# A change to a kernel

A Trainium2 kernel in raw Bass for eight cores. Each change is traced through the code before it is run; then its result is given, and at the end why.

## The inputs

From the reference program:

~~~python
kernel_name = 'mk_adj_preln_d2_adj_r2_82af00'
~~~

The reference program's inputs, by name, type and shape, before any split over the cores:

~~~text
x: float32 [4096, 64]
adj: int32 [4096, 4096]
L0_gnn_W: float32 [64, 64]
L0_gnn_a: float32 [128, 1]
L1_gnn_Qw: float32 [64, 512]
L1_gnn_Qb: float32 [512]
L1_gnn_Kw: float32 [64, 512]
L1_gnn_Kb: float32 [512]
L1_gnn_Vw: float32 [64, 512]
L1_gnn_Vb: float32 [512]
L1_gnn_a: float32 [8, 1024, 8]
L1_gnn_Pw: float32 [512, 64]
L1_gnn_Pb: float32 [64]
~~~

## The kernel

This version passes the check below. Parts that the changes do not touch are left out, as marked.

~~~python
import math
from contextlib import ExitStack
import concourse.bass as bass
from concourse import mybir
def graph_attention_share(nc, x, adj, W0, a0, QKV, a1, Pw, Pb, out):
    f32 = mybir.dt.float32
    bf16 = mybir.dt.bfloat16
    i8 = mybir.dt.int8
    i32 = mybir.dt.int32
    ALU = mybir.AluOpType
    ACT = mybir.ActivationFunctionType
    AX = mybir.AxisListType
    P, NT, F = x.shape
    N = NT * P
    NI, NG, _, G8, CH = adj.shape
    IB = CH // P
# ... lines 17 to 19 left out
    KC = a1.shape[2]
    CL = KC + 1
    KH = CL * H
# ... lines 23 to 28 left out
    RS, PN, TS = 7, 3, 8
    CH2 = 2 * CH
    IB2 = 2 * IB
# ... lines 32 to 34 left out
    SLOPE = 0.2
# ... lines 36 to 40 left out
    EARLY = 4
    JE = EARLY * IB
    ROWS = (13, 8, 18)
    MERGE = 8
    TURNS = (2, 5, 0, 1, 3, 4)
# ... lines 46 to 52 stand in the diff
    with ctx:
        def sem(name):
            return ctx.enter_context(nc.semaphore(name))
        def sb(scope, name, shape, dt):
            return scope.enter_context(nc.sbuf_tensor(name, shape, dt))
        identF = sb(ctx, "identF", [P, P], f32)
        onesF = sb(ctx, "onesF", [P, 1], f32)
        ones_row = sb(ctx, "ones_row", [1, P], f32)
        classneg = sb(ctx, "classneg", [P, CL], f32)
        halfneg = sb(ctx, "halfneg", [P, 1], f32)
# ... lines 63 to 71 left out
        dd = bt
        xs = sb(ctx, "xs", [P, NT, F], f32)
        h0 = sb(ctx, "h0", [P, NT, F], f32)
        sq1 = sb(ctx, "sq1", [P, IB2, F], f32)
# ... lines 76 to 82 stand in the diff
        d0e = sb(ctx, "d0e", [P, NT], f32)
        rd = sb(ctx, "rd", [P, NT], f32)
        sd = sb(ctx, "sd", [P, NT, 2], f32)
        dm = sb(ctx, "dm", [P, 2], f32)
        dtop = sb(ctx, "dtop", [1, 1], f32)
        whmean = sb(ctx, "whmean", [P, F], f32)
        fin0 = sb(ctx, "fin0", [P, IB2, F], f32)
        den0 = sb(ctx, "den0", [P, 3, IB2], f32)
# ... lines 91 to 110 left out
        h0T = hT
# ... lines 112 to 117 left out
        W0e = sb(l0, "W0e", [P, NT, F], f32)
# ... lines 119 to 167 left out
        ps = ctx.enter_context(nc.psum_tensor("ps", [P, 8, CH], f32))
        ld_x = [sem("ld_x0"), sem("ld_x1")]
        ld_w0, ld_w1, ld_pb, consts = sem("ld_w0"), sem("ld_w1"), sem("ld_pb"), sem("consts")
        vstep, fstep, old_scaled = sem("vstep"), sem("fstep"), sem("old_scaled")
        pool_id, ident = sem("pool_id"), sem("ident")
# ... lines 173 to 181 stand in the diff
                                                sem("rd_made"))
        rrow_ps, rrow_z, rrow_done = sem("rrow_ps"), sem("rrow_z"), sem("rrow_done")
        raw_ld = [sem(f"raw_ld{s}") for s in range(RS)]
        cast_done, t0_made, t0_used, den_used = sem("cast_done"), sem("t0_made"), sem("t0_used"), sem("den_used")
        sq_made, flag_in, flag_tr, flag_sum, flag_done = (sem("sq_made"), sem("flag_in"), sem("flag_tr"),
                                                          sem("flag_sum"), sem("flag_done"))
        a0_sb, a0_tr, rec_ready, h_ready = sem("a0_sb"), sem("a0_tr"), sem("rec_ready"), sem("h_ready")
        elu_neg, elu_exp, x_made, x1_kept = sem("elu_neg"), sem("elu_exp"), sem("x_made"), sem("x1_kept")
        wT_ps, wT_sb, s_ps, s_sb = sem("wT_ps"), sem("wT_sb"), sem("s_ps"), sem("s_sb")
        dup_ps, dup_sb, pb_done = sem("dup_ps"), sem("dup_sb"), sem("pb_done")
        t_ps, t_sb, own_ps, own_sb, s_st = sem("t_ps"), sem("t_sb"), sem("own_ps"), sem("own_sb"), sem("s_st")
        bmE_in, bmE_tr, bmE_rep, bmE_ps = sem("bmE_in"), sem("bmE_tr"), sem("bmE_rep"), sem("bmE_ps")
        bm_in, bm_tr, bm_rep, bm_ps = sem("bm_in"), sem("bm_tr"), sem("bm_rep"), sem("bm_ps")
        r_ld = [sem("r_ld0"), sem("r_ld1")]
        r_ready, tab_in, tab_exp = sem("r_ready"), sem("tab_in"), sem("tab_exp")
        abs_done, mask_made, w_staged, t_made, pe_quad = (sem("abs_done"), sem("mask_made"), sem("w_staged"),
                                                          sem("t_made"), sem("pe_quad"))
        acc_ev, acc_tr, accT_done = sem("acc_ev"), sem("acc_tr"), sem("accT_done")
        ab_arg, ab_done, merged, out_st = sem("ab_arg"), sem("ab_done"), sem("merged"), sem("out_st")
        fab_made, old_p, old_s = sem("fab_made"), sem("old_p"), sem("old_s")
        scaled, new_s, total_ps = sem("scaled"), sem("new_s"), sem("total_ps")
        den_done, den_tr, den_got, proj_ps = sem("den_done"), sem("den_tr"), sem("den_got"), sem("proj_ps")
# ... lines 204 to 226 left out
        def unit(u):
            p, g, half = u // (2 * NG1), u // 2 % NG1, u % 2
# ... lines 229 to 234 left out
        def _(sp):
            sp.dma_start(xs[:, 0:NT // 2, :], x[:, 0:NT // 2, :]).then_inc(ld_x[0], 16)
            sp.dma_start(xs[:, NT // 2:NT, :], x[:, NT // 2:NT, :]).then_inc(ld_x[1], 16)
            for t in range(2):
                sp.dma_start(w0b[t * F:(t + 1) * F, t, 0:F], W0).then_inc(ld_w0, 16)
            sp.dma_start(a0s[:, :], a0).then_inc(ld_w0, 16)
            for u in range(NU1):
# ... lines 242 to 250 left out
                c, g, _ = unit(u)
# ... lines 252 to 263 left out
            def program(kvals):
                segs = segments(kvals)
                for g in range(2, len(segs)):
                    S, _, end = segs[g - 2]
# ... lines 268 to 274 left out
        def _(pool):
            nc.gpsimd.memset(identF[:, :], 0.0).then_inc(pool_id, 1)
            pool.wait_ge(pool_id, 1)
            nc.gpsimd.affine_select(out=identF[:, :], in_=identF[:, :], compare_op=ALU.not_equal, fill=1.0, base=0,
                                    pattern=[[-1, P]], channel_multiplier=1).then_inc(ident, 1)
            def program(kvals):
                segs = segments(kvals)
                pool.wait_ge(merged, 4 * (len(segs) - 2))
                for Q, (h0, h1) in enumerate(((0, OLD_P[0]), OLD_P)):
                    pool.wait_ge(fab_made, Q + 1)
                    nc.gpsimd.tensor_tensor(
                        O[:, :, h0:h1, :], O[:, :, h0:h1, :],
# ... lines 287 to 293 stand in the diff
                act.wait_ge(ln_cen, run + 1)
                nc.scalar.activation(sq0[:, t0:t1, :] if run < 2 else sq1[:, 0:t1 - t0, :], h0[:, t0:t1, :], ACT.Square)\
                    .then_inc(ln_sq, 1)
            def cast(u):
# ... lines 298 to 300 left out
                nc.scalar.activation(pos[:, u // 2 % PN, :, u % 2 * CH:(u % 2 + 1) * CH], raw[:, u % RS, :, :], ACT.Relu)\
                    .then_inc(cast_done, 1)
            def rows_half(p, half):
                r = r0[:, p % 2, half * CH:(half + 1) * CH]
                act.wait_ge(rrow_ps, 2 * p + half if p > 0 else 1)
                if p > 0:
                    act.wait_ge(t0_made, (p - 1) * NT)
                nc.scalar.activation(r, ps[:, 2 if p > 0 else 5, :], ACT.Relu, bias=dm[:, 1:2]).then_inc(rrow_z, 1)
            def rows_exp(p):
                act.wait_ge(rrow_z, 2 * p + 2)
# ... lines 311 to 326 stand in the diff
            h0_transposed(3)
            cast(0)
            cast(1)
            act.wait_ge(dshift, 1)
            nc.scalar.activation(th0[:, :], d0[:, :], ACT.Exp, scale=1.0 - SLOPE).then_inc(dexp, 1)
            nc.scalar.activation(d0e[:, :], d0[:, :], ACT.Exp, scale=SLOPE).then_inc(dexp, 1)
# ... lines 333 to 336 left out
            def weights_qk():
                act.wait_ge(wT_ps, 1)
                for dst, bank in ((qT, 3), (kT, 4)):
                    nc.scalar.activation(dst[:, :, :], ps[:, bank, 0:DC * (F + 1)].rearrange("p (c f) -> p c f", f=F + 1),
                                         ACT.Copy).then_inc(wT_sb, 1)
            def weights_v():
                act.wait_ge(wT_ps, 2)
                for hh in range(2):
                    nc.scalar.activation(vT[:, 4 * hh:4 * hh + 4, :],
                                         ps[0:F, 5 + hh, 0:4 * (F + 1)].rearrange("p (h f) -> p h f", f=F + 1),
                                         ACT.Copy).then_inc(wT_sb, 1)
            def weights_s():
                act.wait_ge(s_ps, 1)
                nc.scalar.activation(ss[:, :, :], ps[0:F, 7, 0:2 * KHV].rearrange("p (t c) -> p t c", c=KHV), ACT.Copy)\
                    .then_inc(s_sb, 1)
                nc.scalar.activation(brow[:, :], ps[0:1, 7, 2 * KHV:3 * KHV + F], ACT.Copy).then_inc(s_sb, 1)
                act.wait_ge(s_ps, 2)
                act.wait_ge(consts, CONSTS)
                for p0 in (0, F):
                    nc.scalar.activation(Wb[p0:p0 + F, :, p0:p0 + F],
                                         ps[p0:p0 + F, 3, 0:H // 2 * F].rearrange("p (h f) -> p h f", f=F), ACT.Copy)\
                        .then_inc(s_sb, 1)
            junk = bt[:, :, :].rearrange("p t c -> p (t c)")
            def squares(g):
                act.wait_ge(code_v, 2 * g + 2)
                if g >= 1:
                    act.wait_ge(sq_made, g)
                nc.scalar.activation(junk.bitcast(bf16)[:, 0:G8 * CH],
                                     code[:, g * G8:(g + 1) * G8, :].rearrange("p t i -> p (t i)"), ACT.Square, bias=halfneg[:, :], accum_out=flagsq[:, g:g + 1]).then_inc(sq_made, 1)
# ... lines 366 to 377 stand in the diff
                    half = slice(t * F, (t + 1) * F)
                    for m, dst in enumerate((sa, sbm)):
                        nc.scalar.activation(dst[half, t, 0:KHV], ps[half, 6, m * KHV:(m + 1) * KHV], ACT.Copy)\
                            .then_inc(dup_sb, 1)
                nc.scalar.activation(cb[:, 0:KHV], ps[:, 6, 2 * KHV:3 * KHV], ACT.Copy).then_inc(dup_sb, 1)
            def sums_out(q):
# ... lines 384 to 386 left out
                for m, bank in ((1, 3 * (q % 2) + 1), (0, 3 * (q % 2))):
                    if m == 0:
                        act.wait_ge(t0_used, (q + 1) * NJ)
                    nc.scalar.activation(A0s[:, m, :], ps[:, bank, :], ACT.Copy).then_inc(a0_sb, 1)
            def pair_elu(q):
                t0, t1 = q * IB2, (q + 1) * IB2
                act.wait_ge(h_ready, q + 1)
                nc.scalar.activation(sq1[:, :, :], h0[:, t0:t1, :], ACT.Relu, scale=-1.0).then_inc(elu_neg, 1)
                act.wait_ge(elu_neg, q + 1)
                nc.scalar.activation(sq1[:, :, :], sq1[:, :, :], ACT.Exp, scale=-1.0).then_inc(elu_exp, 1)
            def pair_square(q):
                ln_square(q + 2, q * IB2, (q + 1) * IB2)
                if q == 0:
                    act.wait_ge(x_made, 1)
                    nc.scalar.activation(x1[:, :, :], xs[:, 0:IB, :], ACT.Copy).then_inc(x1_kept, 1)
            def pair_hT(q):
                act.wait_ge(hT_ps, LN0 + q + 1)
                nc.scalar.activation(hT[:, q * IB:(q + 1) * IB, :], ps[:, 6, :]
                                     .rearrange("p (q i) -> p q i", i=P), ACT.Copy).then_inc(hT_sb, 1)
            def t_out(c):
                act.wait_ge(t_ps, c + 1)
                act.wait_ge(sq_made, NG)
                nc.scalar.activation(bt[:, c * IB:(c + 1) * IB, :],
                                     ps[:, 7, 0:IB * KH].rearrange("p (t c) -> p t c", c=KH), ACT.Copy).then_inc(t_sb, 1)
            def own_out():
                act.wait_ge(own_ps, 1)
                nc.scalar.activation(sT[:, :], ps[0:KH, 6, :], ACT.Copy).then_inc(own_sb, 1)
                nc.scalar.activation(LL[:, :, :], ps[:, 7, 0:IB * KH].rearrange("p (t c) -> p t c", c=KH),
                                     ACT.Copy).then_inc(own_sb, 1)
            SQUARES_AT = {(0, 4): 0, (1, 1): 1, (1, 2): 2, (2, 1): 3}
            for u in range(2 * PN, NU1):
                p, g, half = (u // 2 - PN) // NG1, (u // 2 - PN) % NG1, u % 2
                if half == 0:
                    if p == 0 and g == 0:
                        weights_qk()
# ... lines 422 to 429 stand in the diff
                    if p == 2 and g == 4:
                        t_out(1)
                    if p < NP - 1 and g == 3:
                        rows_half(p + 1, 0)
# ... lines 434 to 457 left out
            def program(kvals):
# ... lines 459 to 466 left out
                def rows(g, h0=0, h1=H):
                    act.wait_ge(r_ld[g % 2], 16 * (g // 2 + 1))
                    S = segs[g][0]
                    for h in range(h0, h1):
                        bias = bmnE[:, h:h + 1] if g == 0 else bmn[:, S * H + h:S * H + h + 1]
                        nc.scalar.activation(R[g % 2][:, h, :], R[g % 2][:, h, :], ACT.Exp, bias=bias,
                                             scale=-(1.0 - SLOPE)).then_inc(r_ready, 1)
# ... lines 474 to 485 left out
                def stage(S, jt, heads=range(H)):
                    num = S * NT + jt
                    u = num % US
                    for h in heads:
                        if h % 4 == 0 and num >= US:
                            act.wait_ge(pe_quad, (num - US) * NQ + h // 4 + 1)
                        w = nc.scalar.activation(Ws[:, u, h, :], h0[:, jt, :], ACT.Copy,
                                                 scale=dd[:, jt, S * H + h:S * H + h + 1])
                        if h % 4 == 3:
                            w.then_inc(w_staged, 1)
                def evacuate(g, b):
# ... lines 497 to 504 left out
                    nc.scalar.activation(accS[:, b, :], ps[:, b, :], ACT.Copy).then_inc(acc_ev, 1)
                def transposed(g, b, turn):
# ... lines 507 to 509 left out
                    if b % 3 == 2:
                        if g >= 2:
                            act.wait_ge(scaled, g)
                        nc.scalar.activation(
                            (den if g == 0 else denT)[:, :].rearrange("p (b h) -> p b h", h=H)[:, :, 4 * Q:4 * Q + 4],
                            tr.rearrange("p b (h r) -> p b h r", r=32)[:, :, :, 0], ACT.Copy).then_inc(accT_done, 1)
# ... lines 516 to 518 left out
                    if g == 0:
                        nc.scalar.activation(O[:, :, h:h + 2, :], src, ACT.Copy).then_inc(accT_done, 1)
# ... lines 521 to 523 left out
                    for i in range(IB):
                        for e in range(2):
                            w = nc.scalar.activation(accT[:, i, h + e, :], src[:, i, e, :], ACT.Copy,
                                                     scale=ab[:, 1, i * H + h + e:i * H + h + e + 1])
                    w.then_inc(accT_done, 1)
                def old_sums(g, h):
# ... lines 530 to 532 left out
                    for i in range(IB):
                        w = nc.scalar.activation(O[:, i, h, :], O[:, i, h, :], ACT.Copy,
                                                 scale=ab[:, 0, i * H + h:i * H + h + 1])
# ... lines 536 to 565 left out
                for g, (S, j0, j1) in enumerate(segs):
# ... lines 567 to 569 left out
                    for jt in range(j0, j1):
# ... lines 571 to 592 left out
                        if g < last_seg and at in (ROWS[min(g, 2)] + 1, ROWS[min(g, 2)] + 2):
                            half = at - ROWS[min(g, 2)] - 1
# ... lines 595 to 605 left out
                for h in range(OLD_P[1], H):
                    for b in range(IB):
                        nc.scalar.activation(O[:, b, h, :], O[:, b, h, :], ACT.Copy,
                                             scale=fab[:, 0, b * H + h:b * H + h + 1]).then_inc(old_s, 1)
            both_paths(act, program)
        @block.vector
        def _(dve):
            link = Chain(dve, vstep)
            def ln_step(n, t0, t1, run, square=False):
# ... lines 615 to 627 left out
                elif n == 2:
                    if square:
                        dve.wait_ge(ln_cen, run + 1)
                        link(nc.vector.tensor_tensor(D, C, C, ALU.mult))
                    else:
                        dve.wait_ge(ln_sq, run + 1)
                    link.mark(nc.vector.tensor_reduce(s, D, AX.X, ALU.add))
                elif n == 3:
                    link.mark(nc.vector.tensor_scalar(v, s, 1.0 / F, EPS, ALU.mult, ALU.add))
                elif n == 4:
                    link.mark(nc.vector.tensor_scalar(rr.bitcast(i32), v.bitcast(i32), 1, None, ALU.logical_shift_right))
                elif n == 5:
                    link.mark(nc.vector.tensor_scalar(rr.bitcast(i32), rr.bitcast(i32), -1.0, RSQRT, ALU.mult, ALU.add))
                elif n < LN_LAST and n % 3 == 0:
                    link.mark(nc.vector.scalar_tensor_tensor(out=t, in0=rr, scalar=-0.5, in1=rr, op0=ALU.mult,
                                                             op1=ALU.mult))
                elif n < LN_LAST and n % 3 == 1:
                    link.mark(nc.vector.tensor_tensor(t, t, v, ALU.mult))
                elif n < LN_LAST:
                    step = nc.vector.scalar_tensor_tensor(out=rr, in0=t, scalar=1.5, in1=rr, op0=ALU.add, op1=ALU.mult)
                    if n == LN_LAST - 1 and run < 2:
                        step.then_inc(rr_made, 1)
                    else:
                        link.mark(step)
                elif n == LN_LAST:
                    dve.wait_ge(ln_cen, run + 1)
                    nc.vector.scalar_tensor_tensor(out=C, in0=C, scalar=0.0, in1=wide(rr), op0=ALU.max, op1=ALU.mult)\
                        .then_inc(ln_done, 1)
# ... lines 656 to 662 stand in the diff
            nc.vector.tensor_copy(dupI[:, :, :], identF[0:F, 0:F].unsqueeze(1).to_broadcast([F, 2, F])).then_inc(sel_made, 1)
            nc.vector.tensor_reduce(sel[:, :], identF[:, :].rearrange("p (m a b) -> p m a b", m=2, b=32)[:, :, :, 0], AX.X,
                                    ALU.add).then_inc(sel_made, 1)
            HT = NT // 2
# ... lines 667 to 671 left out
                ln_step(n, HT, NT, 1)
            ln_step(2, 0, HT, 0)
            ln_step(2, HT, NT, 1)
            for n in range(3, LN_LAST):
# ... lines 676 to 684 stand in the diff
            dve.wait_ge(dmax_ps, 1)
# ... lines 686 to 701 stand in the diff
                    for half in range(2):
                        dve.wait_ge(cast_done, 2 * (p * NG1 + jt // UJ) + half + 1)
                    if jt == 0:
                        dve.wait_ge(rrow_done, p + 1)
# ... lines 706 to 710 left out
            def finish_step(q, n):
                sums = ps[:, 6, :].rearrange("p (b m f) -> p m b f", m=2, f=F)
                dens = ps[:, 5, 0:IB2] if q < NP - 1 else ps[:, 7, 0:IB2]
                absent, dn, rec = (den0[:, m, :] for m in range(3))
                hc = h0[:, q * IB2:(q + 1) * IB2, :]
# ... lines 716 to 721 left out
                elif n == 1:
                    link.mark(nc.vector.tensor_tensor(dn, dens, absent, ALU.add))
                elif n == 2:
                    nc.vector.reciprocal(rec, dn).then_inc(rec_ready, 1)
                elif n == 3:
                    dve.wait_ge(mean_sb, 1)
                    link.mark(nc.vector.tensor_tensor(fin0[:, :, :], absent.unsqueeze(2).to_broadcast([P, IB2, F]),
                                                      whmean[:, :].unsqueeze(1).to_broadcast([P, IB2, F]), ALU.mult))
                elif n == 4:
                    dve.wait_ge(rec_ready, q + 1)
                    link.mark(nc.vector.tensor_tensor(hc.rearrange("p (m b) f -> p m b f", m=2), sums,
                                                      rec.rearrange("p (m b) -> p m b", m=2).unsqueeze(3)
                                                      .to_broadcast([P, 2, IB, F]), ALU.mult))
                elif n == 5:
                    nc.vector.tensor_tensor(hc, hc, fin0[:, :, :], ALU.add).then_inc(h_ready, 1)
            def elu_step(q, n):
                t0, t1 = q * IB2, (q + 1) * IB2
                xv = xs[:, t0:t1, :]
                link.after_all()
                if n == 0:
                    dve.wait_ge(h_ready, q + 1)
                    link.mark(nc.vector.scalar_tensor_tensor(out=xv, in0=h0[:, t0:t1, :], scalar=0.0, in1=xv,
                                                             op0=ALU.max, op1=ALU.add))
                elif n == 1:
                    dve.wait_ge(elu_exp, q + 1)
                    nc.vector.scalar_tensor_tensor(out=xv, in0=sq1[:, :, :], scalar=-1.0, in1=xv, op0=ALU.add,
# ... lines 748 to 754 stand in the diff
            for p in range(NP):
# ... lines 756 to 771 stand in the diff
                        nc.vector.tensor_tensor(pb[:, :], pb[:, :], ps[:, 6, 3 * KHV:3 * KHV + F], ALU.add)\
                            .then_inc(pb_done, 1)
                    if p > 0:
                        for n in FINISH_AT.get(jt, ()):
# ... lines 776 to 787 left out
                    if p == NP - 1 and jt == 24:
                        link.after_all()
                        nc.vector.tensor_copy(bmrepE[:, :], bm8E[:, :].to_broadcast([H, P])).then_inc(bmE_rep, 1)
                    if p == NP - 1 and jt == 29:
                        dve.wait_ge(bmE_ps, 1)
                        link(nc.vector.tensor_copy(bmxE[:, :], ps[:, 5, P:P + H]))
                        nc.vector.tensor_tensor(bt[:, 0:JE, 0:H], bt[:, 0:JE, 0:H],
                                                bmxE[:, :].unsqueeze(1).to_broadcast([P, JE, H]), ALU.subtract)\
                            .then_inc(tab_in, 1)
                        link(nc.vector.tensor_tensor(bmcE[:, :], bmxE[:, :], cb[:, 0:H], ALU.add))
                        nc.vector.tensor_scalar(bmnE[:, :], bmcE[:, :], -(1.0 - SLOPE), None, ALU.mult).then_inc(tab_in, 1)
# ... lines 799 to 812 left out
            def program(kvals):
# ... lines 814 to 818 left out
                def probs(g, jt, heads=range(H)):
                    S, j0, _ = segs[g]
# ... lines 821 to 847 left out
                def scale_step(g, n):
                    S = segs[g][0]
                    pres, t1, t2, Lp = (tiny[:, m, :] for m in range(4))
# ... lines 851 to 862 left out
                    elif n == 3 and g == 0:
                        nc.vector.tensor_tensor(cst[:, :], t1, t2, ALU.add).then_inc(scaled, 1)
# ... lines 865 to 873 left out
                    elif n == 6:
                        nc.vector.tensor_tensor(abarg[:, 1, :], Lp, t1, ALU.subtract).then_inc(ab_arg, 1)
# ... lines 876 to 882 left out
                    elif n == 10:
                        nc.vector.tensor_tensor(den[:, :], den[:, :], t2, ALU.add).then_inc(scaled, 1)
                        dve.wait_ge(scaled, g + 1)
                FINISH_AT, LN_AT = {24: 0, 25: 1, 26: 2, 27: 3, 28: 4, 30: 5}, 41
                def wrap_up(p):
# ... lines 888 to 919 left out
                    if p == 98:
                        link.after_all()
                        nc.vector.tensor_copy(bmrep[cols, :], bm8[cols, :].to_broadcast([n * H, P])).then_inc(bm_rep, 1)
# ... lines 923 to 961 left out
                for Q in range(NQ):
# ... lines 963 to 965 left out
                    pres, t1, t2, Lp = (by_block(tiny[:, m, :]) for m in range(4))
# ... lines 967 to 979 left out
                    nc.vector.tensor_tensor(arg1, Lp, t1, ALU.subtract).then_inc(ab_arg, 1)
                    dve.wait_ge(ab_done, last_seg + Q)
                    link.mark(nc.vector.tensor_tensor(denQ, denQ, ab0, ALU.mult))
                    link(nc.vector.tensor_tensor(t2, denTQ, ab1, ALU.mult))
                    link(nc.vector.tensor_tensor(denQ, denQ, t2, ALU.add))
                    link(nc.vector.reciprocal(rdenQ, denQ))
                    nc.vector.tensor_tensor(fab0, ab0, rdenQ, ALU.mult).then_inc(fab_made, 1)
                    link(nc.vector.tensor_tensor(fab1, ab1, rdenQ, ALU.mult))
                    for m in (2 * Q, 2 * Q + 1):
                        h = 2 * m
                        dve.wait_ge(proj_ps, m + 1)
                        link.mark(nc.vector.tensor_tensor(
                            accT[:, :, h:h + 2, :],
                            ps[:, (2, 7, 5, 6)[m], :].rearrange("p (b h f) -> p b h f", b=IB, f=F),
                            wide(fab[:, 1, :])[:, :, h:h + 2, :], ALU.mult))
                    link.after_all()
                    link(nc.vector.tensor_tensor(accT[:, :, 4 * Q:4 * Q + 2, :], accT[:, :, 4 * Q:4 * Q + 2, :],
                                                 accT[:, :, 4 * Q + 2:4 * Q + 4, :], ALU.add))
                    link(nc.vector.tensor_tensor(accT[:, :, 4 * Q, :], accT[:, :, 4 * Q, :], accT[:, :, 4 * Q + 1, :], ALU.add))
                    link(nc.vector.tensor_tensor(res[:, :, :], accT[:, :, 4 * Q, :], (x1, res)[Q][:, :, :], ALU.add))
                dve.wait_ge(total_ps, 1)
                nc.vector.tensor_tensor(res[:, :, :], ps[:, 0, 0:IB * F].rearrange("p (b f) -> p b f", f=F), res[:, :, :],
                                        ALU.add).then_inc(fstep, 1)
                link.n = base
            both_paths(dve, program)
        @block.tensor
        def _(pe):
            pe.wait_ge(ident, 1)
# ... lines 1008 to 1080 stand in the diff
                                               qkv[:, 2, h * F:(h + 1) * F], identF[0:F + 1, 0:F + 1])
                if hh == 1:
# ... lines 1083 to 1089 stand in the diff
                                     start=(c == 0), stop=(c == DC - 1))
            def score_biases():
                for c in range(2 * DC):
                    nc.tensor.matmul(ps[0:1, 7, 2 * KHV:3 * KHV], (qT, kT)[c // DC][:, c % DC, F:F + 1],
# ... lines 1094 to 1106 left out
            def doubled():
                pe.wait_ge(s_sb, 4)
                pe.wait_ge(sel_made, 2)
                nc.tensor.matmul(ps[:, 6, 0:2 * KHV], dupI[:, :, :].rearrange("p t f -> p (t f)"),
                                 ss[:, :, :].rearrange("p t c -> p (t c)"), start=True, stop=True)
                nc.tensor.matmul(ps[:, 6, 2 * KHV:3 * KHV + F], ones_row[:, :], brow[:, :], start=True, stop=True)\
                    .then_inc(dup_ps, 1)
            def products0(p, jq, between):
# ... lines 1115 to 1121 stand in the diff
                bank = 3 * (p % 2)
                def moving(e, half):
                    return T0[:, (p * NT + jq * TG + e) % TS, half * CH:(half + 1) * CH]
                def values():
                    for e in range(TG):
                        for half in range(2):
                            last = nc.tensor.matmul(ps[F * half:F * half + F, bank, :], W0e[:, jq * TG + e, :],
                                                    moving(e, half), start=first and e == 0,
                                                    stop=last_jq and e == TG - 1)
                    return last
                def weights():
                    for half in range(2):
                        for e in range(TG):
                            r, jt = 32 * (2 * half + e), jq * TG + e
                            last = nc.tensor.matmul(ps[r:r + 32, bank + 1, :], d0e[:, jt:jt + 1].to_broadcast([P, 32]),
                                                    moving(e, half), start=first, stop=last_jq, tile_position=(0, r))
                    return last
                if jq % 2 == 0:
                    values()
                    between()
                    weights().then_inc(t0_used, 1)
                else:
                    last = weights()
                    if last_jq:
# ... lines 1146 to 1165 stand in the diff
                if q > 0:
                    pe.wait_ge(h_ready, q)
                    pe.wait_ge(hT_sb, LN0 + q)
                    if q == NP - 2:
                        pe.wait_ge(flag_sum, 1)
                    if q == NP - 1:
                        pe.wait_ge(t_sb, 2 * (q - 1))
# ... lines 1173 to 1179 stand in the diff
                        nc.tensor.transpose(ps[:, 6, blk], A0s[:, 0, blk], identF[:, :])
                    else:
                        last = nc.tensor.matmul(ps[:, 5 if q < NP - 1 else 7, b:IB2:IB], A0s[:, 1, blk], sel[:, :],
                                                start=True, stop=True)
                if part == 1:
                    last.then_inc(a0_tr, 1)
            def pair_hT(q):
                pe.wait_ge(ln_done, q + 1)
                pe.wait_ge(h_ready, min(q + 1, NP))
                if q > 0:
                    pe.wait_ge(hT_sb, LN0 + q)
                if q == 1:
                    pe.wait_ge(own_sb, 1)
                for b in range(IB):
                    t = q * IB2 + 2 * b
                    last = nc.tensor.transpose(ps[:, 6, b * P:(b + 1) * P],
                                               h0[:, t:t + 2, :].rearrange("p t f -> p (t f)"), identF[:, :])
# ... lines 1197 to 1200 left out
                                            w[:, :, :].rearrange("p t c -> p (t c)"), start=True, stop=True)
                return last
            def t_scores(c):
                pe.wait_ge(hT_sb, LN0 + c // 2 + 1)
# ... lines 1205 to 1211 stand in the diff
                    pe.wait_ge(own_sb, 2)
                scores(c, sbm).then_inc(t_ps, 1)
            def own_scores():
                pe.wait_ge(hT_sb, LN0 + 1)
# ... lines 1216 to 1222 left out
            for p in range(NP):
                for jq in range(NJ):
                    def small(part):
                        if p == 0 and jq == 1:
# ... lines 1227 to 1234 stand in the diff
                            if part == 0:
                                score_biases()
                            else:
                                value_bias()
                        if p == 0 and jq == 7 and part == 0:
                            value_weights()
                        if p < NP - 1 and jq in (4, 8) and part == 0:
                            rows_next(p + 1, jq // 8)
                        if p > 0 and jq in (2, 3) and part == 0:
                            sums_T(p - 1, jq - 2)
                    products0(p, jq, lambda: small(0))
# ... lines 1246 to 1253 stand in the diff
                        t_scores(2 * (p - 2))
                    if p > 1 and jq == 5:
                        t_scores(2 * (p - 2) + 1)
                    if p == 2 and jq == 13:
                        pe.wait_ge(flag_in, 1)
                        pe.wait_ge(rec_ready, 2)
                        nc.tensor.transpose(ps[0:1, 5, 0:P], flagsq[:, NG:NG + 1], identF[:, :]).then_inc(flag_tr, 1)
                    if p == 2 and jq == 10:
                        own_scores()
                    if p == NP - 1 and jq == 7:
                        pe.wait_ge(bmE_in, 1)
                        pe.wait_ge(rec_ready, NP - 1)
                        nc.tensor.transpose(ps[0:H, 5, 0:P], bmp[:, 0, 0:H], identF[:, :]).then_inc(bmE_tr, 1)
                    if p == NP - 1 and jq == 10:
                        pe.wait_ge(bmE_rep, 1)
                        nc.tensor.matmul(ps[:, 5, P:P + H], bmrepE[:, :], identF[0:H, 0:H], start=True, stop=True)\
                            .then_inc(bmE_ps, 1)
            def program(kvals):
# ... lines 1272 to 1274 left out
                def wrap_up(jt):
# ... lines 1276 to 1279 left out
                    if jt == 10:
                        pe.wait_ge(bm_in, 1)
                        pe.wait_ge(hT_sb, LN0 + NP)
                        nc.tensor.transpose(ps[0:n * H, 6, 0:P], bmx[:, 0:n * H], identF[:, :]).then_inc(bm_tr, 1)
# ... lines 1284 to 1288 left out
                def products(g, jt, half=None):
# ... lines 1290 to 1306 left out
                    def weights(Q):
                        for hh in range(4):
                            h = 4 * Q + hh
                            last = nc.tensor.matmul(ps[32 * hh:32 * hh + 32, 3 * Q + 2, :],
                                                    dd[:, jt, S * H + h:S * H + h + 1].to_broadcast([P, 32]),
                                                    T[u][:, h, :], start=(jt == j0), stop=(jt == j1 - 1),
                                                    tile_position=(0, 32 * hh))
                        return last
                    if half is not None:
                        ready(half)
                        if jt == NT - 1:
                            weights(half).then_inc(den_done, 1)
                            values(half).then_inc(pe_quad, 1)
# ... lines 1320 to 1420 left out
    for core in range(CORES):
# ... lines 1422 to 1432 left out
~~~

## The check

Each version is built for the chip and then run in the instruction-level simulator with its race detector on. The run must end, and the outputs must be finite and agree with the reference within bounds. A version can fail by a data race, a semaphore race, a deadlock, NaN or inf, wrong values, a read of memory that it has not written, or a refusal by the build. The simulator fills memory that was never written with NaN and refuses most reads of bytes that still belong to an earlier tile.

## Change 1, to the kernel above

~~~diff
--- before.py
+++ after.py
@@ -46,7 +46,9 @@
     FIRST_TURNS, LATER_TURNS = (2, 3, 6, 8, 10, 12), (2, 3, 12, 15, 18, 21)
     LN0 = 4
     OLD_P = (4, 6)
-    WH_BANK = (2, 3, 5, 7)
+    WH_BANK = (0, 1, 2, 3, 7, 4)
+    HT_BANK = (5, 6, 2, 3)
+    WARM = (18, 8, 8)
     out_v = out.rearrange("(b p) f -> p b f", p=P)
     s_dram = nc.dram_tensor("row_scores", (KH, CH), f32).ap()
     ctx = ExitStack()
@@ -76,7 +78,9 @@
         stat = sb(ctx, "stat", [P, 4, NT], f32)
         w0b = sb(ctx, "w0b", [P, 2, F + 2], f32)
         a0s = sb(ctx, "a0s", [F, 2], f32)
-        hm = sb(ctx, "hm", [P, P], f32)
+        hm = sb(ctx, "hm", [F, P], f32)
+        hs = sb(ctx, "hs", [P, F], f32)
+        onesP = sb(ctx, "onesP", [P, P], f32)
         sel = sb(ctx, "sel", [P, 2], f32)
         th0 = sb(ctx, "th0", [P, NT], f32)
         d0 = sb(ctx, "d0", [P, NT], f32)
@@ -173,9 +177,9 @@
         ln_cen, ln_sq, ln_done = sem("ln_cen"), sem("ln_sq"), sem("ln_done")
         hT_ps, hT_sb = sem("hT_ps"), sem("hT_sb")
         w0T_ps, w0T_sb, wa_ps, wa_sb = sem("w0T_ps"), sem("w0T_sb"), sem("wa_ps"), sem("wa_sb")
-        rr_made, wh_ps, sd_ps, sd_sb = sem("rr_made"), sem("wh_ps"), sem("sd_ps"), sem("sd_sb")
-        h_relu, hsum_ps, hm_sb, mean_ps, mean_half, mean_sb = (sem("h_relu"), sem("hsum_ps"), sem("hm_sb"), sem("mean_ps"),
-                                                         sem("mean_half"), sem("mean_sb"))
+        rr_made, sd_ps, sd_sb = sem("rr_made"), sem("sd_ps"), sem("sd_sb")
+        h_relu, hsum_ps, hm_sb, mean_ps, mean_sb = (sem("h_relu"), sem("hsum_ps"), sem("hm_sb"), sem("mean_ps"),
+                                                         sem("mean_sb"))
         dmax_in, dmax_tr, dmax_top, dmax_ps = sem("dmax_in"), sem("dmax_tr"), sem("dmax_top"), sem("dmax_ps")
         zeroed, code_v = sem("zeroed"), sem("code_v")
         dshift, dexp, sel_made, w0e_v, rd_made = (sem("dshift"), sem("dexp"), sem("sel_made"), sem("w0e_v"),
@@ -287,7 +291,7 @@
                         fab[:, 0, :].rearrange("p (b h) -> p b h", h=H)[:, :, h0:h1].unsqueeze(3)
                         .to_broadcast([P, IB, h1 - h0, F]), ALU.mult).then_inc(old_p, 1)
             both_paths(pool, program)
-        CONSTS = 7 + CL
+        CONSTS = 8 + CL
         @block.scalar
         def _(act):
             def ln_square(run, t0, t1):
@@ -311,16 +315,16 @@
                 nc.scalar.activation(r0[:, p % 2, :], r0[:, p % 2, :], ACT.Exp, scale=-(1.0 - SLOPE)).then_inc(rrow_done, 1)
             def h0_transposed(g):
                 act.wait_ge(hT_ps, g + 1)
-                nc.scalar.activation(h0T[:, g * 4:(g + 1) * 4, :], ps[:, g, :].rearrange("p (q i) -> p q i", i=P), ACT.Relu)\
+                nc.scalar.activation(h0T[:, g * 4:(g + 1) * 4, :], ps[:, HT_BANK[g], :].rearrange("p (q i) -> p q i", i=P), ACT.Relu)\
                     .then_inc(hT_sb, 1)
+            ln_square(0, 0, NT // 2)
             act.wait_ge(w0T_ps, 1)
             nc.scalar.activation(w0T[:, :], ps[0:F, 4, 0:F], ACT.Copy).then_inc(w0T_sb, 1)
+            h0_transposed(0)
             act.wait_ge(wa_ps, 1)
             for t in range(2):
                 half = slice(t * F, (t + 1) * F)
                 nc.scalar.activation(w0b[half, t, F:F + 2], ps[half, 4, F:F + 2], ACT.Copy).then_inc(wa_sb, 1)
-            ln_square(0, 0, NT // 2)
-            h0_transposed(0)
             h0_transposed(1)
             ln_square(1, NT // 2, NT)
             h0_transposed(2)
@@ -366,12 +370,12 @@
             def h_positive():
                 act.wait_ge(hT_ps, LN0)
                 nc.scalar.activation(h0[:, :, :], h0[:, :, :], ACT.Relu).then_inc(h_relu, 1)
+            def h_sums_out():
+                act.wait_ge(hsum_ps, 1)
+                nc.scalar.activation(hs[:, :], ps[:, 4, 0:F], ACT.Copy, scale=1.0 / (32 * N)).then_inc(hm_sb, 1)
             def h_means():
-                act.wait_ge(hsum_ps, 1)
-                for t in range(2):
-                    half = slice(t * F, (t + 1) * F)
-                    nc.scalar.activation(hm[half, :], ps[half, 4, t:t + 1].to_broadcast([F, P]), ACT.Copy, scale=1.0 / N)\
-                        .then_inc(hm_sb, 1)
+                act.wait_ge(hsum_ps, 2)
+                nc.scalar.activation(hm[:, :], ps[0:F, 7, P:2 * P], ACT.Copy).then_inc(hm_sb, 1)
             def doubled():
                 act.wait_ge(dup_ps, 1)
                 for t in range(2):
@@ -422,8 +426,9 @@
                     if p == 0 and g == 1:
                         weights_v()
                     if p == 0 and g == 5:
+                        h_sums_out()
+                    if p == 0 and g == 7:
                         h_means()
-                    if p == 0 and g == 7:
                         doubled()
                     if p == 2 and g == 7:
                         own_out()
@@ -656,7 +661,7 @@
             for t in range(2):
                 nc.vector.memset(w0b[t * F:(t + 1) * F, 1 - t, :], 0.0).then_inc(zeroed, 1)
             for a, value in ((sa[:, :, :], 0.0), (sbm[:, :, :], 0.0), (cb[:, :], 0.0), (Wb[:, :, :], 0.0),
-                             (halfneg[:, :], -0.5), (onesF[:, :], 1.0), (ones_row[:, :], 1.0),
+                             (onesP[:, :], 1.0), (halfneg[:, :], -0.5), (onesF[:, :], 1.0), (ones_row[:, :], 1.0),
                              *((classneg[:, c:c + 1], float(-c if c < KC else 1)) for c in range(CL))):
                 nc.vector.memset(a, value).then_inc(consts, 1)
             dve.wait_ge(ident, 1)
@@ -676,9 +681,15 @@
                 ln_step(n, 0, NT, 1)
             dve.wait_ge(rr_made, 1)
             dve.wait_ge(sd_ps, 1)
-            nc.vector.tensor_tensor(sd[:, :, :], ps[:, 4, P:P + 2 * NT].rearrange("p (t c) -> p t c", c=2),
-                                    stat[:, 2, :].unsqueeze(2).to_broadcast([P, NT, 2]), ALU.mult).then_inc(sd_sb, 1)
-            dve.wait_ge(sd_sb, 1)
+            W2 = F + 2
+            for bank, b, t0, t1 in ((slice(0, 4), 0, 0, 24), (slice(7, 8), 0, 24, 30), (slice(4, 5), W2, 30, NT)):
+                n = (t1 - t0) // (bank.stop - bank.start)
+                nc.vector.tensor_tensor(
+                    sd[:, t0:t1, :].rearrange("p (b t) c -> p b t c", t=n),
+                    ps[:, bank, b:b + n * W2].rearrange("p b (t c) -> p b t c", c=W2)[:, :, :, F:W2],
+                    stat[:, 2, t0:t1].rearrange("p (b t) -> p b t", t=n).unsqueeze(3)
+                    .to_broadcast([P, bank.stop - bank.start, n, 2]), ALU.mult).then_inc(sd_sb, 1)
+            dve.wait_ge(sd_sb, 3)
             nc.vector.tensor_reduce(dm[:, 0:1], sd[:, :, 1], AX.X, ALU.max).then_inc(dmax_in, 1)
             dve.wait_ge(dmax_tr, 1)
             nc.vector.tensor_reduce(dtop[:, :], ps[0:1, 4, 2 * P:3 * P], AX.X, ALU.max).then_inc(dmax_top, 1)
@@ -686,16 +697,19 @@
             link(nc.vector.tensor_copy(dm[:, 1:2], ps[:, 4, 3 * P:3 * P + 1]))
             nc.vector.tensor_scalar(d0[:, :], sd[:, :, 1], dm[:, 1:2], None, ALU.subtract).then_inc(dshift, 1)
             def values0(k):
-                dve.wait_ge(wh_ps, (2, 4, 8, 8)[k])
                 dve.wait_ge(rd_made, 1)
-                t0, t1 = (0, G8, 3 * G8, 2 * G8)[k], (0, G8, 3 * G8, 2 * G8)[k] + G8
-                nc.vector.tensor_tensor(W0e[:, t0:t1, :], ps[:, WH_BANK[k], :].rearrange("p (t f) -> p t f", f=F),
-                                        rd[:, t0:t1].unsqueeze(2).to_broadcast([P, G8, F]), ALU.mult).then_inc(w0e_v, 1)
+                t0, t1 = 6 * k, min(6 * k + 6, NT)
+                b = 0 if k < 5 else F + 2
+                nc.vector.tensor_tensor(
+                    W0e[:, t0:t1, :], ps[:, WH_BANK[k], b:b + (t1 - t0) * (F + 2)]
+                    .rearrange("p (t c) -> p t c", c=F + 2)[:, :, 0:F],
+                    rd[:, t0:t1].unsqueeze(2).to_broadcast([P, t1 - t0, F]), ALU.mult).then_inc(w0e_v, 1)
             dve.wait_ge(rrow_ps, 1)
             nc.vector.tensor_scalar(r0[:, 0, CH:2 * CH], ps[:, 6, :], dm[:, 1:2], 0.0, ALU.add, ALU.max).then_inc(rrow_z, 1)
             dve.wait_ge(dexp, 2)
             nc.vector.tensor_tensor(rd[:, :], stat[:, 2, :], d0e[:, :], ALU.mult).then_inc(rd_made, 1)
             values0(0)
+            values0(1)
             def probs0(p, jt):
                 num = p * NT + jt
                 if jt % UJ == 0:
@@ -748,7 +762,7 @@
                                                    op1=ALU.add).then_inc(x_made, 1)
             def pair_ln(q, n, square=False):
                 ln_step(n, q * IB2, (q + 1) * IB2, q + 2, square)
-            VALUES0_AT = {1: 1, 3: 2, 5: 3}
+            VALUES0_AT = {1: (3, 5), 3: (2,), 5: (4,)}
             FINISH_AT = {16: (0, 1), 17: (2, 3), 18: (4,), 19: (5,)}
             ELU_AT = {19: 0, 24: 1}
             LN_AT = {24: (0,), 25: (1,), 28: (2,), 29: (3, 4, 5, 6, 7, 8), 30: (9, 10, 11, 12, 13, 14), 31: (15,)}
@@ -756,16 +770,14 @@
                 for jt in range(NT):
                     probs0(p, jt)
                     if p == 0 and jt in VALUES0_AT:
-                        values0(VALUES0_AT[jt])
+                        for k in VALUES0_AT[jt]:
+                            values0(k)
                     if p == 0 and (jt == 2 or jt > 0 and jt % UJ == 0):
                         dve.wait_ge(raw_ld[2 * (jt // UJ) % RS], 16 * (2 * (jt // UJ) // RS + 1))
                         classes(jt // UJ).then_inc(code_v, 1)
-                    if p == 1 and jt == 6:
+                    if p == 1 and jt == 12:
                         dve.wait_ge(mean_ps, 1)
-                        nc.vector.tensor_copy(whmean[:, :], ps[:, 5, 0:F]).then_inc(mean_half, 1)
-                        dve.wait_ge(mean_half, 1)
-                        nc.vector.tensor_tensor(whmean[:, :], whmean[:, :], ps[:, 5, F + 2:2 * F + 2], ALU.add)\
-                            .then_inc(mean_sb, 1)
+                        nc.vector.tensor_copy(whmean[:, :], ps[:, 7, 0:F]).then_inc(mean_sb, 1)
                     if p == 1 and jt == 4:
                         dve.wait_ge(ld_pb, 16)
                         dve.wait_ge(dup_sb, 5)
@@ -1008,73 +1020,71 @@
             def h_transposed(g):
                 pe.wait_ge(ln_cen, g // 2 + 1)
                 for q in range(4):
-                    last = nc.tensor.transpose(ps[:, g, q * P:(q + 1) * P],
+                    last = nc.tensor.transpose(ps[:, HT_BANK[g], q * P:(q + 1) * P],
                                                h0[:, 8 * g + 2 * q:8 * g + 2 * q + 2, :].rearrange("p t f -> p (t f)"),
                                                identF[:, :])
                 last.then_inc(hT_ps, 1)
-            ORDER_WH = (0, 1, 2, 3, 6, 7, 4, 5)
-            def scores_h(g):
-                pe.wait_ge(hT_sb, g + 1)
+            def w_h(q0, q1):
+                pe.wait_ge(hT_sb, (q1 + 3) // 4)
+                if q0 >= 6:
+                    pe.wait_ge(hT_sb, 4)
                 pe.wait_ge(wa_sb, 2)
                 pe.wait_ge(zeroed, 2)
-                for q in range(4 * g, 4 * g + 4):
-                    last = nc.tensor.matmul(ps[:, 4, P + 4 * q:P + 4 * q + 4], h0T[:, q, :], w0b[:, :, F:F + 2], start=True,
-                                            stop=True)
+                for q in range(q0, q1):
+                    b = q % 3 * 2 * (F + 2) if q < 15 else F + 2
+                    last = nc.tensor.matmul(ps[:, WH_BANK[q // 3], b:b + 2 * (F + 2)], h0T[:, q, :],
+                                            w0b[:, :, :].rearrange("p t f -> p (t f)"), start=True, stop=True)
                 return last
-            def w_h(k):
-                c = ORDER_WH[k]
-                for q in range(2):
-                    last = nc.tensor.matmul(ps[:, WH_BANK[k // 2], (2 * (c % 2) + q) * P:(2 * (c % 2) + q + 1) * P],
-                                            h0T[:, 2 * c + q, :], w0b[:, :, 0:F], start=True, stop=True)
-                last.then_inc(wh_ps, 1)
             def rows_s(t0, t1):
                 for t in range(t0, t1):
                     last = nc.tensor.transpose(ps[:, 5 + t // IB, t % IB * P:(t % IB + 1) * P],
                                                sd[:, t, 0:1].to_broadcast([P, P]), identF[:, :])
                 return last
+            def warm(n):
+                for _ in range(n):
+                    nc.tensor.matmul(ps[:, 5, 0:P], identF[:, :], identF[:, :], start=True, stop=True)
+            warm(WARM[0])
             pe.wait_ge(ld_w0, 48)
             nc.tensor.transpose(ps[0:F, 4, 0:F], w0b[0:F, 0, 0:F], identF[0:F, 0:F]).then_inc(w0T_ps, 1)
+            h_transposed(0)
             pe.wait_ge(w0T_sb, 1)
             for p0 in (0, F):
                 last = nc.tensor.matmul(ps[p0:p0 + F, 4, F:F + 2], w0T[:, :], a0s[:, :], start=True, stop=True)
             last.then_inc(wa_ps, 1)
-            for g in range(4):
-                h_transposed(g)
-            for g in range(4):
-                last = scores_h(g)
-            last.then_inc(sd_ps, 1)
-            for k in range(4):
-                w_h(k)
-            pe.wait_ge(sd_sb, 1)
-            rows_s(0, 2)
+            h_transposed(1)
+            w_h(0, 4)
+            h_transposed(2)
+            h_transposed(3)
+            w_h(4, 6)
+            w_h(6, NT // 2).then_inc(sd_ps, 1)
+            pe.wait_ge(hT_sb, 2)
+            warm(WARM[1])
             pe.wait_ge(dmax_in, 1)
             nc.tensor.transpose(ps[0:1, 4, 2 * P:3 * P], dm[:, 0:1], identF[:, :]).then_inc(dmax_tr, 1)
-            rows_s(2, 4)
+            rows_s(0, 3)
             pe.wait_ge(dmax_top, 1)
             nc.tensor.matmul(ps[:, 4, 3 * P:3 * P + 1], ones_row[:, :], dtop[:, :], start=True, stop=True).then_inc(dmax_ps, 1)
-            rows_s(4, IB2).then_inc(rrow_ps, 1)
-            w_h(6)
-            w_h(7)
+            rows_s(3, IB2).then_inc(rrow_ps, 1)
             pe.wait_ge(rrow_z, 2)
-            w_h(4)
-            w_h(5)
+            warm(WARM[2])
             def rows_next(q, half):
                 if half > 0 or q > 1:
                     pe.wait_ge(rrow_z, 2 * q + half)
+                else:
+                    pe.wait_ge(w0e_v, 5)
                 for b in range(IB):
                     t = q * IB2 + half * IB + b
                     last = nc.tensor.transpose(ps[:, 2, b * P:(b + 1) * P], sd[:, t, 0:1].to_broadcast([P, P]), identF[:, :])
                 last.then_inc(rrow_ps, 1)
             def weights_qk(w):
                 pe.wait_ge(ld_w1, 48)
-                pe.wait_ge(w0e_v, 2)
+                pe.wait_ge(w0e_v, 4)
                 for c in range(DC):
                     last = nc.tensor.transpose(ps[:, 3 + w, c * (F + 1):(c + 1) * (F + 1)], qkv[:, w, c * P:(c + 1) * P],
                                                identF[0:F + 1, 0:F + 1])
                 if w == 1:
                     last.then_inc(wT_ps, 1)
             def weights_v(hh):
-                pe.wait_ge(w0e_v, 3)
                 pe.wait_ge(rrow_z, 2)
                 for h in range(4 * hh, 4 * hh + 4):
                     last = nc.tensor.transpose(ps[0:F, 5 + hh, (h % 4) * (F + 1):(h % 4 + 1) * (F + 1)],
@@ -1083,7 +1093,7 @@
                     last.then_inc(wT_ps, 1)
             def score_weights(half):
                 pe.wait_ge(wT_sb, 2)
-                pe.wait_ge(w0e_v, 4)
+                pe.wait_ge(w0e_v, 6)
                 for c in range(DC):
                     nc.tensor.matmul(ps[0:F, 7, half * KHV:(half + 1) * KHV], (qT, kT)[half][:, c, 0:F],
                                      av[:, half * DC + c, :, :].rearrange("p k h -> p (k h)"),
@@ -1115,7 +1125,7 @@
                 t1 = (jq + 1) * TG
                 pe.wait_ge(t0_made, p * NT + t1)
                 if p == 0:
-                    pe.wait_ge(w0e_v, 1 if t1 <= G8 else 2 if t1 <= 2 * G8 else 4)
+                    pe.wait_ge(w0e_v, 2 if t1 <= 12 else 5 if t1 <= 24 else 6)
                 elif jq == 0 and p > 1:
                     pe.wait_ge(a0_sb, 2 * (p - 1))
                 first, last_jq = jq == 0, jq == NJ - 1
@@ -1146,20 +1156,24 @@
                         last.then_inc(den_used, 1)
                     between()
                     values().then_inc(t0_used, 1)
-            def h_sums(q0, q1):
+            def h_sums():
                 pe.wait_ge(h_relu, 1)
                 pe.wait_ge(rr_made, 1)
                 pe.wait_ge(wT_sb, 2)
-                for q in range(q0, q1):
-                    last = nc.tensor.matmul(ps[:, 4, 0:2], h0[:, 2 * q:2 * q + 2, :].rearrange("p t f -> p (t f)"),
-                                            stat[:, 2, 2 * q:2 * q + 2], start=(q == 0), stop=(q == NT // 2 - 1))
-                if q1 == NT // 2:
-                    last.then_inc(hsum_ps, 1)
+                for t in range(NT):
+                    r = 32 * (t % 4)
+                    last = nc.tensor.matmul(ps[r:r + 32, 4, 0:F], stat[:, 2, t:t + 1].to_broadcast([P, 32]), h0[:, t, :],
+                                            start=(t < 4), stop=(t >= NT - 4), tile_position=(0, r))
+                last.then_inc(hsum_ps, 1)
+            def h_total():
+                pe.wait_ge(hm_sb, 1)
+                pe.wait_ge(consts, CONSTS)
+                pe.wait_ge(s_sb, 4)
+                nc.tensor.matmul(ps[0:F, 7, P:2 * P], hs[:, :], onesP[:, :], start=True, stop=True).then_inc(hsum_ps, 1)
             def wh_mean():
                 pe.wait_ge(hm_sb, 2)
                 pe.wait_ge(s_sb, 4)
-                nc.tensor.matmul(ps[:, 5, 0:2 * (F + 2)], hm[:, :], w0b[:, :, :].rearrange("p t f -> p (t f)"), start=True,
-                                 stop=True).then_inc(mean_ps, 1)
+                nc.tensor.matmul(ps[:, 7, 0:F], hm[:, :], w0b[0:F, 0, 0:F], start=True, stop=True).then_inc(mean_ps, 1)
             def sums_T(q, part):
                 pe.wait_ge(a0_sb, 2 * (q + 1))
                 pe.wait_ge(sel_made, 2)
@@ -1173,7 +1187,6 @@
                 else:
                     pe.wait_ge(dup_sb, 5)
                     pe.wait_ge(pb_done, 1)
-                    pe.wait_ge(mean_sb, 1)
                 for b in range(IB):
                     blk = slice(b * P, (b + 1) * P)
                     if part == 0:
@@ -1205,7 +1218,7 @@
                 if c > 0:
                     pe.wait_ge(t_sb, c)
                 else:
-                    pe.wait_ge(hm_sb, 2)
+                    pe.wait_ge(mean_sb, 1)
                 if c == 2 * (NP - 2):
                     pe.wait_ge(rec_ready, NP)
                 if c == 2:
@@ -1227,8 +1240,12 @@
                             weights_qk(part)
                         if p == 0 and jq == 2:
                             weights_v(part)
-                        if p == 0 and jq in (8, 9):
-                            h_sums(8 * (jq - 8) + 4 * part, 8 * (jq - 8) + 4 * part + 4)
+                        if p == 0 and jq == 9 and part == 0:
+                            h_sums()
+                        if p == 0 and jq == 13 and part == 0:
+                            h_total()
+                        if p == 1 and jq == 1 and part == 0:
+                            wh_mean()
                         if p == 0 and jq == 5:
                             score_weights(part)
                         if p == 0 and jq == 6:
@@ -1246,8 +1263,6 @@
                     small(1)
                     if p == 0 and jq == 12:
                         doubled()
-                    if p == 0 and jq == 14:
-                        wh_mean()
                     if p > 0 and jq == NJ - 1:
                         pair_hT(p - 1)
                     if p > 1 and jq == 2:
~~~

### Trace

1. The hunks, in order.
 - Constants: `WH_BANK` becomes (0,1,2,3,7,4), `HT_BANK` = (5,6,2,3), `WARM` is new.
 - SBUF: `hm` shrinks to [F,P]; `hs` [P,F] and `onesP` [P,P] are new.
 - Semaphores: `wh_ps` and `mean_half` go; `CONSTS` rises by one.
 - ACT: `h0_transposed` reads `HT_BANK[g]`; the prologue is reordered; `h_sums_out` (bank 4) is new; `h_means` reads bank 7.
 - DVE: `onesP` memset; `sd` in three products; `values0` in six blocks of up to 6 tiles; `VALUES0_AT`; the `whmean` copy moves to p=1, jt=12, bank 7.
 - PE: `w_h` replaces the score/value pair; warm matmuls; `w0e_v` thresholds; `h_sums`, `h_total`, `wh_mean`; the `mean_sb` wait moves from `sums_T` to `t_scores(0)`.

2. Sizes. P=128, F=64 (halves of `w0b`), CH=512, IB=4, IB2=8, NT=32, NP=4, TG=2, NJ=16. `w_h` writes 132 fp32 per q, three per bank: columns 0 to 395, inside the 512 of a bank. For q=15, `b` = 66, so bank 4 holds columns 66 to 197. `w0T` and `wa` hold 0 to 65 there, and dmax holds 256 to 384. No overlap.

3. Does the prologue deadlock? ACT: `ln_square(0)` needs ln_cen 1, then w0T, then `h0_transposed(0)`, then wa, then groups 1, square 1, 2, 3. PE: w0T transpose, `h_transposed(0)`, wait `w0T_sb`, wa matmuls, `h_transposed(1)`, `w_h(0, 4)` with hT_sb≥(4+3)//4=1 and wa_sb≥2, then groups 2 and 3. Each PE wait for `w0T_sb`, `hT_sb` or `wa_sb` is met by an ACT instruction whose own input PE has already issued. `w_h(4, 6)` waits hT_sb≥2, and q=4,5 lie in group 1. `w_h(6, 16)` waits 4. No cycle.

4. Are banks reused too early there? Groups 2 and 3 are transposed into banks 2 and 3, and `w_h` overwrites these only after hT_sb≥4, when ACT has read both. Bank 4 takes q=15 after wa_sb≥2. `warm(18)` writes bank 5 before `h_transposed(0)` on the same PE, and the Trainium skill's TensorE page says matmuls complete in program order. `identF` is covered by `pe.wait_ge(ident, 1)`. The second warm run follows hT_sb 4, so ACT has left bank 5.

5. The `sd` products. First: banks 0 to 3, n=6, operands [P,4,6,2], `stat` viewed as (4,6) and broadcast over 2. Bank k holds q=3k..3k+2, i.e. t=6k..6k+5, which matches. Second: bank 7, t 24..29. Third: bank 4 from column 66, n=2, t 30,31. Each has one PSUM input, legal on VectorE. `sd_ps` is on the last `w_h` matmul, and PE order covers the others. After it PE writes only bank 5 until `dmax_in`, so no bank conflict.

6. PE lost `pe.wait_ge(sd_sb, 1)`. Can `rows_s(0, 3)` read an unfinished `sd`? It follows `pe.wait_ge(dmax_in, 1)`; that increment sits on a reduce issued after `dve.wait_ge(sd_sb, 3)`. All three writes are done. The dmax transpose with its first flag clears bits in bank 4 but, as the PSUM page says, not data, so columns 66 to 197 survive for `values0(5)`.

7. `values0` lost its `wh_ps` wait. DVE already waited for `sd_ps`, which now covers all of `w_h`. The order is k=0,1, then 3,5 (jt 1), 2 (jt 3), 4 (jt 5). Counts: after 2, banks 0 and 1 are free; after 4, banks 3 and 4 as well; after 5, bank 2; after 6, bank 7.
 - `products0` at p=0 writes banks 0 and 1 after w0e_v≥2, and its tiles 0 to 11 are ready.
 - t1 of 14 to 24 waits 5: blocks 0,1,2,3,5 are present. t1>24 waits 6: block 4 is in.
 - `weights_qk` (banks 3, 4) waits 4; `rows_next(1, 0)` (bank 2) waits 5; `score_weights` (bank 7) waits 6.
 - `weights_v` uses banks 5 and 6, which no longer hold values; rrow_z≥2 covers the ACT and DVE reads of them.
 DVE reaches jt 5 with no PE slot wait needed, since `TS` = 8, so none of these blocks.

8. `h_sums`. Out rows r..r+31 receive the sum over p of rr·h0 for t with t%4 = r/32. `start=(t < 4)` gives each quadrant its own first flag, and zero regions are per quadrant. Every partition's row is its quadrant's partial, so the column sum of all 128 is 32 times the total; the scale 1/(32·N) and `onesP` give the mean as [F,P]. Then `hm.T @ w0b[0:F, 0, 0:F]` gives mean·W0 on every row, what the two block halves added up to before. K=64 on partitions 0 to 63 for both operands. Values agree.

9. Bank 4 in `h_sums`: wT_sb≥2 covers the ACT read of kT, and DVE block 5 was earlier. `h_total` waits hm_sb 1, so the ACT read of bank 4 is finished before p=1 writes banks 3 and 4; its s_sb≥4 covers bank 3 and the reads of bank 7. `onesP` is covered by consts 8+CL; the list has 8 entries plus CL classes, equal to the count.

10. Waits of the mean chain. ACT g=5 waits hsum_ps 1 (PE jq 9, needs t0_made 20, cast group 4). ACT g=7 waits hsum_ps 2 (PE jq 13, needs t0_made 28, cast group 6). ACT is then at group 10, with groups up to 9 cast. `doubled` at jq 12 is before it. `wh_mean` at p=1, jq 1 waits hm_sb 2 from that ACT point, which needed only p=0 work. DVE at p=1, jt=12 waits mean_ps; PE's next blockers, `sums_T(0, 0)` at jq 2 with `pb_done` from jt 4, do not depend on jt 12. No cycle.

11. Bank 7 after `wh_mean`: the copy reads 0:F, and the next writer shown is `t_scores(0)` at p=2, which waits mean_sb 1. `wh_mean` overwrites after hm_sb 2, when ACT has read P:2P. `finish_step` n==3 at jt 17 waits mean_sb, which jt 12 issues earlier. Bank 5 in `sums_T(0, 1)` no longer holds the mean, so the removed wait leaves nothing open; dup_sb 5 comes after ACT's read of the vT banks in ACT order.

12. Third warm run: bank 5 after rrow_z 2, so the ACT read of rows is complete. The total for SBUF cannot be formed; growth is 256+512 bytes per partition. Uses of `wh_ps` in left-out lines cannot be seen.

13. Forecast: no fault found. The riskiest new access is the overwrite of banks 0 and 1 by `products0` while DVE still holds W·h there; `pe.wait_ge(w0e_v, 2 if t1 <= 12 ...)` closes it. The version is expected to pass.

Verdict before the run: it passes the check (chance of passing: 88 in 100).

### Result

The version passed the check. It also gave the right result on a Trainium2 chip.

## Why change 1 passed

A near version failed with a data race:

~~~text
PsumBankConflict: PSUM bank conflict (core 0): PE WRITE(ps) and the earlier Activation READ(ps) both use PSUM bank 4, partitions 0-31, and nothing orders them: the earlier instruction is Activation instruction #48 and engine PE is only synchronized with Activation instructions through #45.
Prior Instruction I-374 : ACT Activation wait:S[hsum_ps]>=2 out=[dt.float32@hm_set:[[128, 64], [1, 128]]] in=[dt.float32@ps_set+2176:[[4096, 64], [1, 128]], 0, 1, 0] func=ActivationFunctionType.Copy  update:S[hm_sb]++1
[cut]
~~~

From that version to this one:

~~~diff
--- before.py
+++ after.py
@@ -376,5 +376,5 @@
             def h_means():
                 act.wait_ge(hsum_ps, 2)
-                nc.scalar.activation(hm[:, :], ps[0:F, 4, P:2 * P], ACT.Copy).then_inc(hm_sb, 1)
+                nc.scalar.activation(hm[:, :], ps[0:F, 7, P:2 * P], ACT.Copy).then_inc(hm_sb, 1)
             def doubled():
                 act.wait_ge(dup_ps, 1)
@@ -1169,5 +1169,6 @@
                 pe.wait_ge(hm_sb, 1)
                 pe.wait_ge(consts, CONSTS)
-                nc.tensor.matmul(ps[0:F, 4, P:2 * P], hs[:, :], onesP[:, :], start=True, stop=True).then_inc(hsum_ps, 1)
+                pe.wait_ge(s_sb, 4)
+                nc.tensor.matmul(ps[0:F, 7, P:2 * P], hs[:, :], onesP[:, :], start=True, stop=True).then_inc(hsum_ps, 1)
             def wh_mean():
                 pe.wait_ge(hm_sb, 2)
~~~

The place that could most easily break is the PSUM bank holding the summed means between `h_total` and the ACT copy in `h_means`. At p=1, `products0` uses `bank = 3 * (p % 2)`, so its `weights()` writes bank 4. The first wait on `hm_sb` 2 is in `wh_mean`, placed at p=1, jq=1, after the jq=0 products.

In the near version the total lay in bank 4. The message names the ACT read I-374 at `ps_set+2176`, which is 4·512+128, column P of bank 4, with PE ordered only through Activation #45 while the read is #48. The part of the message that is printed does not name the PE instruction. Partitions 0-31 fit the r=0 matmul of `weights()`, so jq=0 of p=1 is the likely writer.

Here the total goes to `ps[0:F, 7, P:2 * P]`. The next PE write shown in bank 7 is `wh_mean`, behind `pe.wait_ge(hm_sb, 2)`. The earlier read of bank 4 in `h_sums_out` is covered by `pe.wait_ge(hm_sb, 1)` in `h_total`. The added `pe.wait_ge(s_sb, 4)` orders the ACT reads of bank 7 in `weights_s` before the new write. Later, `t_scores(0)` waits `mean_sb` 1, after the DVE copy.

The skill's PSUM page gives the rule: two engines on one bank and quadrant need ordering, whatever the columns.

The trace in hindsight. The forecast was right. Steps 9 and 11 decided it: step 9 frees bank 4 through `hm_sb` 1 before p=1, and step 11 has `wh_mean` overwrite bank 7 "after hm_sb 2" and `t_scores(0)` wait `mean_sb` 1. Step 13 named banks 0 and 1 as the riskiest access, while the near version's failure lay on the mean's path.

Step 7's remark that no slot wait is needed with `TS` = 8, step 10's "groups up to 9 cast" and step 12's doubt about left-over uses of `wh_ps` rested on left-out lines. The pass shows that no deadlock or build refusal came from them.

To carry over. When a small result is parked in a PSUM bank that a later pass reuses, find the first later write to that bank and quadrant by another engine and check that a wait that covers the reader's last read comes before it, not merely before the result's own consumer.
